# A change to a kernel

A Trainium2 kernel in raw Bass. Each change is traced through the code before it is run; then its result is given, and at the end why.

## The inputs

From the reference program:

~~~python
kernel_name = 'mk_flamingo_gated_d2_seqx_r8_f6c735'
~~~

The reference program's inputs, by name, type and shape:

~~~text
x: float32 [32, 64, 256]
ctx_512: float32 [32, 64, 64]
g_xattn: float32 [2]
g_ffn: float32 [2]
L0_xattn_q_norm_w: float32 [256]
L0_xattn_k_norm_w: float32 [64]
L0_xattn_w_out: float32 [256, 256]
L0_ffn_router_scale: float32 [256]
L0_ffn_gate_w: float32 [256, 8]
L0_ffn_gate_up: float32 [8, 256, 512]
L0_ffn_down: float32 [8, 256, 256]
L0_ffn_per_expert_scale: float32 [8]
L1_xattn_Wq: float32 [2048, 256]
L1_xattn_w_kc_q: float32 [16, 128, 192]
L1_xattn_w_kc_kv: float32 [16, 128, 64]
L1_xattn_W_qr: float32 [16, 192, 64]
L1_xattn_W_kr: float32 [16, 64, 64]
L1_xattn_Wo: float32 [256, 2048]
L1_ffn_gate_w: float32 [256, 768]
L1_ffn_up_w: float32 [256, 768]
L1_ffn_down_w: float32 [768, 256]
L1_ffn_gate_scale: float32 [768]
L1_ffn_up_scale: float32 [768]
L1_ffn_down_scale: float32 [256]
~~~

## The kernel

This version passes the check below. Parts that the changes do not touch are left out, as marked.

~~~python
import concourse.bass as bass
from concourse import mybir
from contextlib import ExitStack
FP32 = mybir.dt.float32
F32R = mybir.dt.float32r
BF16 = mybir.dt.bfloat16
I32 = mybir.dt.int32
U32 = mybir.dt.uint32
ALU = mybir.AluOpType
ACT = mybir.ActivationFunctionType
AX = mybir.AxisListType
B, S, C, DCTX = 32, 64, 256, 64
P = 128
NT = B * S // P
NBLK, TPB = NT // 4, 4
BT = TPB * P
CT = C // P
H, HD, KVH = 16, 16, 4
NE, ED = 8, 256
KD, DCQ, R = 128, 192, 64
# ... lines 21 to 30 left out
class Link:
    def __init__(self, eng, sem, base=0):
        self.eng, self.sem, self.base, self.n = eng, sem, base, 0
    def __call__(self, ins):
        ins.then_inc(self.sem, 1)
        self.n += 1
        self.eng.wait_ge(self.sem, self.base + self.n)
def rsqrt(nc, link, y, v, tmp):
    link(nc.vector.tensor_scalar(tmp.bitcast(I32), v.bitcast(I32), 1, None, ALU.logical_shift_right))
    estimate = 0x5F3759DF - (3 << 23) - (1 << 31)
    link(nc.vector.tensor_scalar(y.bitcast(I32), tmp.bitcast(I32), -1.0, float(estimate), ALU.mult, ALU.add))
    for i in range(3):
        link(nc.vector.scalar_tensor_tensor(tmp, v, 4.0 ** (3 - i), y, ALU.mult, ALU.mult))
        link(nc.vector.tensor_tensor(tmp, tmp, y, ALU.mult))
        link(nc.vector.scalar_tensor_tensor(y, tmp, -3.0, y, ALU.add, ALU.mult))
def split_passes(hi, lo):
    return ((hi[0], hi[1]), (lo[0], hi[1]), (hi[0], lo[1]))
def ln_rstd(nc, g, link, second_eps=None):
    bn, mean, var, d = g["bn"], g["mean"][:], g["var"][:], g["ta"][:, 0]
    link(nc.vector.tensor_tensor(d, bn[:, :, 1], bn[:, :, 4], ALU.subtract))
    link(nc.vector.tensor_tensor(var, bn[:, :, 2], bn[:, :, 5], ALU.add))
    nc.vector.tensor_tensor(mean, bn[:, :, 1], bn[:, :, 4], ALU.add)
# ... lines 53 to 55 left out
    link(nc.vector.scalar_tensor_tensor(var, d, 0.25, var, ALU.mult, ALU.add))
    v = g["ta"]
    if second_eps is None:
        link(nc.vector.tensor_scalar(v[:, 0], var, LN_EPS, None, ALU.add))
        rsqrt(nc, link, g["r"][:, 0], v[:, 0], g["tb"][:, 0])
    else:
        nc.vector.tensor_scalar(v[:, 0], var, LN_EPS, None, ALU.add)
        link(nc.vector.tensor_scalar(v[:, 1], var, 1.0 + second_eps, LN_EPS * second_eps, ALU.mult, ALU.add))
        rsqrt(nc, link, g["r"][:], v[:], g["tb"][:])
        link(nc.vector.tensor_tensor(v[:, 0], v[:, 0], g["r"][:, 0], ALU.mult))
        link(nc.vector.tensor_tensor(g["r2"][:], v[:, 0], g["r"][:, 1], ALU.mult))
def stack_kernel(nc, a, out):
    top = ExitStack()
    def scope(stack, phase=""):
        def sb(name, shape, dt=FP32):
            return stack.enter_context(nc.sbuf_tensor(phase + name, shape, dt))
        def pb(name, shape, dt=FP32):
            return stack.enter_context(nc.psum_tensor(phase + name, shape, dt))
        def sem(name):
            return stack.enter_context(nc.semaphore(phase + name))
        return sb, pb, sem
    with top:
        sb, _, _ = scope(top)
        g = {
            "x": sb("x_res", [P, NT, C]),
            "const": sb("const", [P, C_MASK]),
            "kvr": sb("kv_roped_dup", [P, B, DCTX]),
            "mhi": sb("m_hi", [P, CT, H * DCTX], F32R),
# ... lines 84 to 91 stand in the diff
            "dsg": sb("ffn_down_scale", [P, C]),
            "bn": sb("bn_stats", [P, NT, 6]),
            "mean": sb("mean", [P, NT]),
            "var": sb("variance", [P, NT]),
            "r": sb("rstd", [P, 2, NT]),
            "r2": sb("second_rstd", [P, NT]),
            "ta": sb("small_a", [P, 2, NT]),
            "tb": sb("small_b", [P, 2, NT]),
        }
        with ExitStack() as es:
            sbm, _, _ = scope(es)
            g["whi"] = sbm("moe_hi", [P, NE, 1536], F32R)
            g["wlo"] = sbm("moe_lo", [P, NE, 1536], F32R)
            with ExitStack() as es0:
# ... lines 106 to 108 left out
                g["kr"] = sb0("k_roped", [P, NT, DCTX])
# ... lines 110 to 124 left out
def setup_phase(nc, a, g, sb, pb, sem):
    ident = g["const"][:, C_ID:C_ID + P]
    ctx = sb("ctx_tok", [P, NT, DCTX])
    kn = sb("k_normed", [P, NT, DCTX])
    rk = sb("k_rstd", [P, NT])
    ms = sb("k_mean_sq", [P, NT])
    tmp = sb("newton", [P, NT])
    kt1 = sb("k_cos", [P, NT, DCTX])
    kt2 = sb("k_sin", [P, NT, DCTX])
# ... lines 134 to 140 left out
    gw = sb("router_w", [P, CT, NE])
    rsc = sb("router_scale", [P, CT])
    mask = sb("mask", [P, 512])
    ps_w = pb("ps_woutT", [P, 512])
# ... lines 145 to 148 left out
    with nc.Block() as block:
# ... lines 150 to 158 left out
        def _(act):
# ... lines 160 to 170 left out
            act.dma_start(gw[:], a["L0_ffn_gate_w"].rearrange("(t p) e -> p t e", p=P)).then_inc(s_small, 16)
# ... lines 172 to 180 left out
            act.activation(g["woutT"][:], ps_w[:], ACT.Copy)
# ... lines 182 to 184 left out
        def _(pe):
            pe.wait_ge(s_const, 16)
            pe.wait_ge(s_wo, 4 * 16)
            for g2 in range(2):
                for ot in range(2):
                    last = nc.tensor.transpose(ps_w[:, (2 * g2 + ot) * P:(2 * g2 + ot + 1) * P],
                                               wout[:, ot, g2 * P:(g2 + 1) * P], ident)
            last.then_inc(s_wt, 1)
        @block.vector
        def _(dve):
            link = Link(dve, s_v)
            dve.wait_ge(s_ctx, 16)
            link(nc.vector.tensor_tensor(kn[:], ctx[:], ctx[:], ALU.mult))
            link(nc.vector.tensor_reduce(ms[:], kn[:], AX.X, ALU.add))
            link(nc.vector.tensor_scalar(ms[:], ms[:], 1.0 / DCTX, RMS_EPS, ALU.mult, ALU.add))
# ... lines 200 to 203 left out
            for w, nh, cw, sw in ((qw, H, g["cqw"], g["sqw"]), (kw, KVH, ckw, skw)):
# ... lines 205 to 209 left out
            nc.vector.tensor_tensor(kt1[:], kn[:], bc(ckw[:], 1, NT), ALU.mult)
            k4, s4 = (v.rearrange("p t (h d) -> p t h d", d=HD) for v in (kn[:], kt2[:]))
            w4 = bc(skw[:].rearrange("p (h d) -> p h d", d=HD), 1, NT)
            nc.vector.tensor_tensor(s4[:, :, :, 0:8], k4[:, :, :, 8:16], w4[:, :, :, 0:8], ALU.mult)
            link(nc.vector.tensor_tensor(s4[:, :, :, 8:16], k4[:, :, :, 0:8], w4[:, :, :, 8:16], ALU.mult))
            link(nc.vector.tensor_tensor(g["kr"][:], kt1[:], kt2[:], ALU.add))
            nc.vector.tensor_copy(g["identb"][:], ident)
# ... lines 217 to 222 left out
            dve.wait_ge(s_small, 8 * 16)
            link(last)
            for t in range(CT):
                nc.vector.tensor_scalar(gw[:, t], gw[:, t], rsc[:, t:t + 1], float(C) ** -0.5,
# ... lines 227 to 234 stand in the diff
            ln_rstd(nc, g, link, RMS_EPS)
        @block.gpsimd
        def _(pool):
            link = Link(pool, s_g)
# ... lines 239 to 242 left out
            link(nc.gpsimd.tensor_tensor(g["kvr"][:, :, 0:32], g["ctxdup"][:, :, 32:64], bc(sin1[:, 0:32], 1, B), ALU.mult))
            link(nc.gpsimd.tensor_tensor(g["kvr"][:, :, 32:64], g["ctxdup"][:, :, 0:32], bc(sin1[:, 32:64], 1, B), ALU.mult))
            link(nc.gpsimd.tensor_tensor(g["kvr"][:], kv1[:], g["kvr"][:], ALU.add))
def attn0_phase(nc, a, g, sb, pb, sem):
    ident = g["const"][:, C_ID:C_ID + P]
    VW = HD + 1
    HH = H // 2
# ... lines 250 to 255 left out
    kbd = sb("k_blockdiag", [P, 4, 4, S])
    pr_ = sb("probs", [P, H, S])
    pT = sb("probsT", [P, H // 2, P])
    vbd = sb("v_blockdiag", [P, 2, KVH, 2 * VW])
    on = sb("heads_out", [P, H, HD])
    oT = sb("heads_outT", [P, 2, P])
    mx = sb("score_max", [P, H])
    rec = sb("sum_recip", [P, H])
    stage = sb("moe_stage", [P, 1536])
    ps_s = pb("ps_scores", [P, 2, 512])
    ps_pT = pb("ps_probsT", [P, H // 2, P])
    ps_qk = pb("ps_qkT", [P, 4, P])
    ps_o = pb("ps_heads", [P, 512])
    ps_oT = pb("ps_headsT", [P, 512])
    ps_y = pb("ps_y", [P, 512])
    pso = ps_o[:, 0:H * VW]
# ... lines 272 to 278 left out
    with nc.Block() as block:
        @block.sync
        def _(sp):
# ... lines 282 to 289 left out
            with sp.Fori(1, NE) as e:
# ... lines 291 to 293 left out
        def _(pool):
# ... lines 295 to 300 left out
            def repeat_k(t, first=False):
                if not first:
# ... lines 303 to 305 left out
            def values(t, first=False):
                if not first:
                    pool.wait_ge(s_pv, t)
                dst = vbd[:].rearrange("p b g (h w) -> p (b g) h w", w=VW)[:, :, :, 0:HD]
                src = g["ctxdup"][:, bass.ds(2 * t, 2), :].rearrange("p b (g d) -> p (b g) d", d=HD)
                nc.gpsimd.tensor_tensor(dst, bc(src, 2, 2), bc(bc(half, 1, 2 * KVH), 3, HD), ALU.mult).then_inc(s_vb, 1)
            def expert(e):
                pool.wait_ge(s_whi, e + 1)
                nc.gpsimd.tensor_tensor(g["wlo"][:, e, :], stage[:], g["whi"][:, e, :].bitcast(FP32),
                                        ALU.subtract).then_inc(s_wlo, 1)
            ones = vbd[:].rearrange("p b g (h w) -> p (b g) h w", w=VW)[:, :, :, HD]
            nc.gpsimd.tensor_copy(ones, bc(half, 1, 2 * KVH)).then_inc(s_v0, 1)
            repeat_k(0, first=True)
# ... lines 319 to 321 left out
            def step(t, first=False):
                repeat_k(t + 2)
                rotate(t + 2)
                values(t, first)
            step(0, first=True)
# ... lines 327 to 336 left out
        def _(dve):
            def rope_norm(t):
                nc.vector.tensor_scalar(qn[:], g["x"][:, t, :], g["mean"][:, bass.ds(t, 1)], g["r"][:, 1, bass.ds(t, 1)],
                                        ALU.subtract, ALU.mult).then_inc(s_qn, 1)
                dve.wait_ge(s_qn, t + 1)
                nc.vector.tensor_tensor(qc[:], qn[:], g["cqw"][:], ALU.mult).then_inc(s_qc, 1)
            def rope_sum(t, first=False):
                dve.wait_ge(s_qc, t + 1)
                dve.wait_ge(s_rot, 2 * (t + 1))
                if not first:
                    dve.wait_ge(s_qkT, t)
                nc.vector.tensor_tensor(qr[:], qc[:], qs[:], ALU.add).then_inc(s_qr, 1)
            def shift(t, j):
# ... lines 350 to 353 left out
                hs = slice(HH * j, HH * (j + 1))
                sv = ps_s[:, j].rearrange("p (h k) -> p h k", k=S)
                nc.vector.tensor_reduce(mx[:, hs], sv, AX.X, ALU.max).then_inc(s_mx, 1)
                dve.wait_ge(s_mx, n)
                nc.vector.tensor_tensor(pr_[:, hs], sv, bc(mx[:, hs], 2, S), ALU.subtract).then_inc(s_sh, 1)
# ... lines 359 to 364 left out
            def residual(t):
                dve.wait_ge(s_y, t + 1)
                nc.vector.scalar_tensor_tensor(g["x"][:, t, :], ps_y[:, 0:C], g["tg"][:, 0:1], g["x"][:, t, :],
                                               ALU.mult, ALU.add).then_inc(s_x, 1)
# ... lines 369 to 395 left out
        def _(act):
# ... lines 397 to 408 left out
            def probsT(t):
                act.wait_ge(s_pT, t + 1)
                nc.scalar.activation(pT[:], ps_pT[:], ACT.Copy).then_inc(s_pTe, 1)
            def headsT(t):
                act.wait_ge(s_oT, t + 1)
                nc.scalar.activation(oT[:], ps_oT[:, 0:2 * P], ACT.Copy).then_inc(s_oTe, 1)
            def expert(e):
                act.wait_ge(s_wl, 32 * (e + 1))
                nc.scalar.activation(g["whi"][:, e, :], stage[:], ACT.Copy).then_inc(s_whi, 1)
# ... lines 418 to 430 left out
            step(0, first=True)
# ... lines 432 to 439 left out
            step(15, scores=False, keys=False)
            headsT(15)
        @block.tensor
        def _(pe):
            def qkT(t):
# ... lines 445 to 447 left out
                for c in range(2):
                    nc.tensor.transpose(ps_qk[:, c], qr[:, c * P:(c + 1) * P], ident)
                for c in range(2):
                    last = nc.tensor.transpose(ps_qk[:, 2 + c], kr[:, c * P:(c + 1) * P], ident)
                last.then_inc(s_qkT, 1)
            def scores(t):
                pe.wait_ge(s_qkE, t + 1)
                for g2 in range(2):
                    nc.tensor.matmul(ps_s[:, g2], g["identb"][:], g["maskb"][:], start=True, stop=False,
                                     skip_group_check=True)
                    for b2 in range(2):
                        for ct in range(2):
                            o = ct * 256
                            last = nc.tensor.matmul(ps_s[64 * b2:64 * b2 + 64, g2, o:o + 256],
                                                    qT[64 * g2:64 * g2 + 64, ct, 64 * b2:64 * b2 + 64],
                                                    kbd[64 * g2:64 * g2 + 64, 2 * ct + b2],
                                                    start=False, stop=True, skip_group_check=True)
                    last.then_inc(s_sc, 1)
            def probsT(t):
                pe.wait_ge(s_pr, 2 * t + 2)
                for q in range(H // 2):
                    last = nc.tensor.transpose(ps_pT[:, q], pr_[:, 2 * q:2 * q + 2].rearrange("p h k -> p (h k)"), ident)
                last.then_inc(s_pT, 1)
            def heads(t):
                pe.wait_ge(s_pTe, t + 1)
                pe.wait_ge(s_vb, t + 1)
                for b2 in range(2):
                    for q in range(H // 2):
                        kvh = 2 * ((q // 2) % 2) + q // 4
                        last = nc.tensor.matmul(pso[64 * b2:64 * b2 + 64, q * 2 * VW:(q + 1) * 2 * VW],
                                                pT[:, q, 64 * b2:64 * b2 + 64], vbd[:, b2, kvh],
                                                start=True, stop=True)
                last.then_inc(s_pv, 1)
            def headsT(t):
                pe.wait_ge(s_on, t + 1)
                ov = on[:].rearrange("p (c h) d -> p c (h d)", c=2)
                for c in range(2):
                    last = nc.tensor.transpose(ps_oT[:, c * P:(c + 1) * P], ov[:, c], ident)
# ... lines 486 to 491 left out
            def step(t, first=False, next_scores=True, keys=True):
                probsT(t)
                if not first:
                    headsT(t - 1)
                if next_scores:
                    scores(t + 1)
                if not first:
# ... lines 499 to 504 left out
            scores(0)
            qkT(1)
            step(0, first=True)
            with pe.Fori(1, NT - 2) as t:
                step(t)
            step(NT - 2, keys=False)
            step(NT - 1, next_scores=False, keys=False)
            headsT(NT - 1)
            project(NT - 1)
def moe_phase(nc, a, g, sb, pb, sem):
    ident = g["const"][:, C_ID:C_ID + P]
    y = sb("y", [P, TPB, C])
    yhi = sb("yT_hi", [P, CT, BT], F32R)
    ylo = sb("yT_lo", [P, CT, BT], F32R)
    gl = sb("gelu", [P, 2, BT])
    ac = sb("act", [P, 2, BT])
    ahi = sb("act_hi", [P, 2, 2, BT], F32R)
    alo = sb("act_lo", [P, 2, 2, BT], F32R)
    lg = sb("logits", [P, TPB, NE])
    pb_ = sb("router_probs", [P, TPB, NE])
# ... lines 525 to 530 left out
    c0 = sb("comb0", [P, TPB, NE])
    c1 = sb("comb1", [P, TPB, NE])
    comb = sb("comb", [P, TPB, NE])
# ... lines 534 to 545 left out
    ps_g = [pb(f"ps_gate{f}", [P, BT]) for f in range(2)]
    ps_u = [pb(f"ps_up{f}", [P, BT]) for f in range(2)]
    ps_t = pb("ps_yT", [P, CT, BT])
    ps_d = pb("ps_down", [P, TPB, C])
    s_v = sem("dve_step")
    s_yn, s_yt, s_yh, s_yl = sem("y_normed"), sem("y_transposed"), sem("y_hi"), sem("y_lo")
    s_lg, s_rx, s_re = sem("logits_ready"), sem("router_shifted"), sem("router_exp")
    s_gu, s_gl, s_ac, s_ah, s_al = sem("gate_up_ready"), sem("gelu_ready"), sem("act_ready"), sem("act_hi"), sem("act_lo")
# ... lines 554 to 560 stand in the diff
        @block.sync
        def _(sp):
            def load(gr):
                hs = bass.ds(GH * gr, GH)
                hk = bass.ds(KD * GH * gr, KD * GH)
                sp.dma_start(wkcq[:], a["L1_xattn_w_kc_q"][hs].rearrange("h k q -> k h q")).then_inc(s_wl, 16)
                for t in range(2):
                    src = a["L1_xattn_W_qr"][hs, 96 * t:96 * t + 96, :].rearrange("h q r -> q h r")
                    sp.dma_start(wqr[:, t], src).then_inc(s_wl, 16)
                sp.dma_start(wkr[:], a["L1_xattn_W_kr"][hs].rearrange("h d r -> d h r")).then_inc(s_wl, 16)
                src = a["L1_xattn_Wq"].rearrange("(h k) c -> k h c", k=KD)[:, hs, :]
                sp.dma_start(wq[:], src).then_inc(s_wl, 16)
                sp.dma_start(wkv[:], a["L1_xattn_w_kc_kv"][hs].rearrange("h k d -> k h d")).then_inc(s_wl, 16)
                src = a["L1_xattn_Wo"].rearrange("(t o) n -> o t n", o=P)[:, :, hk]
                sp.dma_start(wo[:], src).then_inc(s_wl, 16)
# ... lines 576 to 580 left out
        def _(dve):
            def normed(k):
                for u in range(TPB):
                    t = TPB * k + u
                    nc.vector.tensor_scalar(y[:, u], g["x"][:, t, :], g["mean"][:, bass.ds(t, 1)], g["r"][:, 0, bass.ds(t, 1)],
                                            ALU.subtract, ALU.mult).then_inc(s_yn, 1)
            def low(k):
                dve.wait_ge(s_yh, k + 1)
                nc.vector.tensor_tensor(ylo[:], ps_t[:], yhi[:].bitcast(FP32), ALU.subtract).then_inc(s_yl, 1)
            def shift(k):
# ... lines 591 to 601 stand in the diff
                link(nc.vector.tensor_tensor(pb_[:], pb_[:], bc(m4[:], 2, NE), ALU.mult))
                dve.sem_inc(s_pw, 1)
                for u in range(TPB):
                    last = nc.vector.max(top8[:, u], pb_[:, u])
                link(last)
                link(nc.vector.tensor_tensor(s4[:], top8[:, :, 0], top8[:, :, 1], ALU.add))
# ... lines 608 to 613 left out
                link(nc.vector.reciprocal(m4[:], s4[:]))
                link(nc.vector.tensor_tensor(tw[:], top8[:, :, 0:2], bc(m4[:], 2, 2), ALU.mult))
                iota = bc(g["const"][:, C_IOTA:C_IOTA + NE], 1, TPB)
                for c, j in ((c0, 0), (c1, 1)):
# ... lines 618 to 624 stand in the diff
            def mix(k, e):
                for u in range(TPB):
                    t = TPB * k + u
                    if u % 2 == 0:
                        dve.wait_ge(s_dn, 2 * NE * k + (2 * e + u // 2 + 1))
                    if e:
                        dve.wait_ge(s_mix, TPB * NE * k + (TPB * (e - 1) + u + 1))
                    nc.vector.scalar_tensor_tensor(g["x"][:, t, :], ps_d[:, u], comb[:, u, e:e + 1], g["x"][:, t, :],
                                                   ALU.mult, ALU.add).then_inc(s_mix, 1)
            def statistics(k):
                for u in range(TPB):
                    t = TPB * k + u
                    dve.wait_ge(s_mix, TPB * NE * k + (TPB * (NE - 1) + u + 1))
                    nc.vector.bn_stats(g["bn"][:, t, :], g["x"][:, t, :])
            def products(k, e):
                n = MT * k + (e + 1)
                if e == 0:
                    dve.wait_ge(s_mt, n)
                    nc.vector.tensor_copy(kcqT, ps_t[0:96].rearrange("p t (h k) -> p t h k", h=GH)).then_inc(s_me, 1)
                elif e == 1:
                    dve.wait_ge(s_mt, n)
                    nc.vector.tensor_copy(a1T[:], ps_t[:, 0, 0:2 * KD].rearrange("p (h k) -> p h k", h=2)).then_inc(s_me, 1)
                elif e == 3:
                    dve.wait_ge(s_mt, n)
                    nc.vector.tensor_copy(a2[:], ps_t[:, :, 0:2 * DCTX].rearrange("p h (q d) -> p h q d", q=2)).then_inc(s_me, 1)
                elif e == 4:
                    dve.wait_ge(s_me, ME * k + 6)
                    nc.vector.tensor_tensor(g["mlo"][:, :, bass.ds(k * 256, 256)], ps_t[:, 0].rearrange("p (t n) -> p t n", t=CT),
                                            g["mhi"][:, :, bass.ds(k * 256, 256)].bitcast(FP32),
                                            ALU.subtract).then_inc(s_me, 1)
            def act_(k, e, f):
                m = 2 * NE * k + (2 * e + f + 1)
                if not isinstance(m, int):
                    m = dve.snap(m)
                dve.wait_ge(s_gl, m)
                nc.vector.tensor_tensor(ac[:, f], gl[:, f], ps_u[f][:], ALU.mult).then_inc(s_ac, 1)
                dve.wait_ge(s_ah, m)
                nc.vector.tensor_tensor(alo[:, e % 2, f], ac[:, f], ahi[:, e % 2, f].bitcast(FP32),
                                        ALU.subtract).then_inc(s_al, 1)
            def block_(k, last=False):
                for e in range(NE - 1):
                    act_(k, e + 1, 0)
                    act_(k, e + 1, 1)
                    if e == NE - 2 and not last:
# ... lines 669 to 673 left out
                if last:
                    mix(k, NE - 1)
                else:
                    shift(k + 1)
                    act_(k + 1, 0, 0)
                    router(k + 1)
                    act_(k + 1, 0, 1)
                    mix(k, NE - 1)
                statistics(k)
                if not last:
                    weights(k + 1)
# ... lines 685 to 694 stand in the diff
            block_(NBLK - 1, last=True)
        @block.scalar
        def _(act):
            def high(k):
                act.wait_ge(s_yt, k + 1)
                nc.scalar.activation(yhi[:], ps_t[:], ACT.Copy).then_inc(s_yh, 1)
            def router(k):
                act.wait_ge(s_rx, k + 1)
                nc.scalar.activation(pb_[:], lg[:], ACT.Exp).then_inc(s_re, 1)
            def products(k, e):
                n = MT * k + (e + 1)
                if e == 1:
                    act.wait_ge(s_mt, n)
                    nc.scalar.activation(krT[:], ps_t[:, 1, 0:2 * DCTX], ACT.Copy).then_inc(s_me, 1)
                elif e == 2:
                    act.wait_ge(s_mt, n)
                    nc.scalar.activation(woT, ps_t[:].rearrange("p t (h c) -> p (t h) c", h=2), ACT.Copy).then_inc(s_me, 1)
                elif e == 4:
                    act.wait_ge(s_mt, n)
                    nc.scalar.activation(g["pm"][:, bass.ds(k * 2, 2), :], ps_t[:, 1].rearrange("p (t n) -> p t n", t=2), ACT.Copy)
                    nc.scalar.activation(g["mhi"][:, :, bass.ds(k * 256, 256)], ps_t[:, 0].rearrange("p (t n) -> p t n", t=CT),
                                         ACT.Copy).then_inc(s_me, 1)
            def act_(k, e):
                for f in range(2):
                    m = 2 * NE * k + (2 * e + f + 1)
                    if not isinstance(m, int):
                        m = act.snap(m)
                    act.wait_ge(s_gu, m)
                    nc.scalar.activation(gl[:, f], ps_g[f][:], ACT.Gelu).then_inc(s_gl, 1)
                    act.wait_ge(s_ac, m)
                    nc.scalar.activation(ahi[:, e % 2, f], ac[:, f], ACT.Copy).then_inc(s_ah, 1)
            def block_(k, last=False):
                for e in range(NE - 1):
                    act_(k, e + 1)
                    products(k, e)
                if not last:
                    high(k + 1)
# ... lines 732 to 739 stand in the diff
        @block.tensor
        def _(pe):
            whi, wlo = g["whi"], g["wlo"]
            def yT(k):
                for u in range(TPB):
                    pe.wait_ge(s_yn, TPB * k + (u + 1))
                    for c in range(CT):
                        last = nc.tensor.transpose(ps_t[:, c, u * P:(u + 1) * P], y[:, u, c * P:(c + 1) * P], ident)
                last.then_inc(s_yt, 1)
# ... lines 749 to 759 stand in the diff
                    if not first:
                        pe.wait_ge(s_ac, 2 * NE * k + 2 * (e - 1) + (f + 1))
                    for ps, o in ((ps_g[f], f * P), (ps_u[f], ED + f * P)):
                        for j, (w, yy) in enumerate(split_passes((whi, yhi), (wlo, ylo))):
                            for c in range(CT):
                                last = nc.tensor.matmul(ps[:], w[:, e, c * 512 + o:c * 512 + o + P], yy[:, c],
                                                        start=(j + c == 0), stop=(j == 2 and c == 1))
                    last.then_inc(s_gu, 1)
            def down(k, e, first=False):
                pe.wait_ge(s_al, 2 * NE * k + 2 * (e + 1))
                for u in range(TPB):
                    if not first and u % 2 == 0:
                        pe.wait_ge(s_mix, TPB * NE * k + TPB * (e - 1) + (u + 2))
                    for j, (w, aa) in enumerate(split_passes((whi, ahi), (wlo, alo))):
# ... lines 774 to 776 left out
                                                    start=(j + f == 0), stop=(j == 2 and f == 1))
                    if u % 2:
                        last.then_inc(s_dn, 1)
            def products(k, e):
                heads = [(h, h // 2, h % 2) for h in range(GH)]
                if e == 0:
                    pe.wait_ge(s_wl, 16 * LOADS * (k + 1))
                    for t in range(2):
                        for h in range(GH):
                            last = nc.tensor.transpose(ps_t[0:96, t, h * KD:(h + 1) * KD],
                                                       wkcq[:, h, 96 * t:96 * t + 96], ident)
                elif e == 1:
                    pe.wait_ge(s_me, ME * k + 1)
                    for h, pr, h2 in heads:
                        for t in range(2):
                            nc.tensor.matmul(ps_t[64 * h2:64 * h2 + 64, 0, pr * KD:(pr + 1) * KD],
                                                    wqr[:, t, h], kcqT[:, t, h], start=(t == 0), stop=(t == 1))
                    for pr in range(2):
                        last = nc.tensor.transpose(ps_t[:, 1, pr * DCTX:(pr + 1) * DCTX],
                                                   wkr[:, 2 * pr:2 * pr + 2, :].rearrange("p h r -> p (h r)"),
                                                   ident[0:DCTX, 0:DCTX])
                elif e == 2:
                    pe.wait_ge(s_me, ME * k + 3)
                    for h in range(GH):
                        for ot in range(2):
                            o = (h % 2) * C + ot * P
                            last = nc.tensor.transpose(ps_t[:, h // 2, o:o + P], wo[:, ot, h * KD:(h + 1) * KD], ident)
                elif e == 3:
                    pe.wait_ge(s_me, ME * k + 4)
                    for h, pr, h2 in sorted(heads, key=lambda v: v[2]):
                        last = nc.tensor.matmul(ps_t[:, h2, pr * DCTX:(pr + 1) * DCTX], a1T[64 * h2:64 * h2 + 64, pr],
                                                krT[64 * h2:64 * h2 + 64, pr], start=True, stop=True)
                elif e == 4:
                    pe.wait_ge(s_me, ME * k + 5)
                    for h, pr, h2 in heads:
                        nc.tensor.matmul(ps_t[64 * h2:64 * h2 + 64, 1, pr * C:(pr + 1) * C], wkv[:, h], woT[:, h],
                                         start=True, stop=True)
                    for ct in range(CT):
                        for h, pr, h2 in heads:
                            o = (ct * GH + h) * DCTX
                            last = nc.tensor.matmul(ps_t[:, 0, o:o + DCTX], wq[:, h, ct * P:(ct + 1) * P], a2[:, h2, pr],
# ... lines 818 to 821 left out
            def block_(k, first=False, last=False):
                for e in range(NE):
                    if e + 1 < NE:
                        up(k, e + 1)
                        products(k, e)
                    elif not last:
                        logits(k + 1)
                        up(k + 1, 0)
                    if e == NE - 2 and not last:
                        pe.wait_ge(s_me, ME * (k + 1))
# ... lines 832 to 839 stand in the diff
            block_(NBLK - 1, last=True)
def attn1_phase(nc, a, g, sb, pb, sem):
    ident = g["const"][:, C_ID:C_ID + P]
    NP = H // 2
    HH = H // 2
# ... lines 845 to 853 stand in the diff
    mx = sb("score_max", [P, H])
    sm = sb("prob_sum", [P, H])
    rec = sb("sum_recip", [P, H])
    raw = sb("ffn_raw", [P, 3 * 1536])
    QN = 3 * 1536 // NBLK
    p2 = sb("power_of_two", [P, QN])
    rnd = sb("rounded", [P, QN])
    ps_s = pb("ps_scores", [P, 2, 512])
# ... lines 862 to 872 stand in the diff
                                   sem("ctx_in_sbuf"), sem("y_ready"))
    s_x, s_yf = sem("x_updated"), sem("y_bank_free")
    QSTEPS = 6
    with nc.Block() as block:
        @block.sync
        def _(sp):
            for j, (name, t) in enumerate((("L1_ffn_gate_w", 2), ("L1_ffn_up_w", 2), ("L1_ffn_down_w", 6))):
# ... lines 880 to 882 left out
        def _(pool):
            half = g["const"][:, C_HALF:C_HALF + 2]
            def keys(t, u, first=False):
                if not first:
                    pool.wait_ge(s_c, t - (TPB - 1))
# ... lines 888 to 893 stand in the diff
                for u in range(TPB):
                    keys(TPB * k + u, u)
        @block.vector
        def _(dve):
            def const_or_snap(n):
                return n if isinstance(n, int) else dve.snap(n)
            def normed(k):
                for u in range(TPB):
                    t = TPB * k + u
                    nc.vector.tensor_scalar(y[:, u], g["x"][:, t, :], g["mean"][:, bass.ds(t, 1)], g["r"][:, 0, bass.ds(t, 1)],
                                            ALU.subtract, ALU.mult).then_inc(s_yn, 1)
            def low(k):
                dve.wait_ge(s_yh, k + 1)
                nc.vector.tensor_tensor(ylo[:], ps_c[:], yhi[:].bitcast(FP32), ALU.subtract).then_inc(s_yl, 1)
            def ffn_weights(k):
                link = Link(dve, s_q8, k * QSTEPS)
# ... lines 910 to 912 left out
                link(nc.vector.tensor_tensor(rnd[:], w, p2[:], ALU.add))
                link(nc.vector.tensor_tensor(rnd[:], rnd[:], p2[:], ALU.subtract))
                link(nc.vector.tensor_scalar(p2[:], rnd[:], OVERFLOW, 0.0, ALU.mult, ALU.mult))
                link(nc.vector.tensor_tensor(g["wq8"][:, bass.ds(k * QN, QN)], rnd[:], p2[:], ALU.add))
                assert link.n == QSTEPS
            def shift(t, j):
                n = const_or_snap(2 * t + (j + 1))
                hs = slice(HH * j, HH * (j + 1))
                sv = ps_s[:, j].rearrange("p (h k) -> p h k", k=S)
# ... lines 922 to 924 left out
                nc.vector.tensor_tensor(z[:, hs], sv, bc(mx[:, hs], 2, S), ALU.subtract).then_inc(s_sh, 1)
            def normalise(t, j):
                n = const_or_snap(2 * t + (j + 1))
                hs = slice(HH * j, HH * (j + 1))
                dve.wait_ge(s_ex, n)
                nc.vector.tensor_reduce(sm[:, hs], z[:, hs], AX.X, ALU.add).then_inc(s_sum, 1)
# ... lines 931 to 933 left out
                nc.vector.tensor_tensor(z[:, hs], z[:, hs], bc(rec[:, hs], 2, S), ALU.mult).then_inc(s_pr, 1)
            def residual(t):
                n = const_or_snap(t + 1)
                dve.wait_ge(s_y, n)
                nc.vector.scalar_tensor_tensor(g["x"][:, t, :], ps_y[:, 0:C], g["tg"][:, 1:2], g["x"][:, t, :],
                                               ALU.mult, ALU.add).then_inc(s_x, 1)
# ... lines 940 to 951 left out
                            normalise(t + 1, j)
                    residual(t)
                    if u == 1 and not last:
                        normed(k + 1)
# ... lines 956 to 961 stand in the diff
            for j in range(2):
                shift(0, j)
                normalise(0, j)
            with dve.Fori(0, NBLK - 1) as k:
# ... lines 966 to 968 left out
        def _(act):
            def high(k):
                act.wait_ge(s_yt, k + 1)
                nc.scalar.activation(yhi[:], ps_c[:], ACT.Copy).then_inc(s_yh, 1)
# ... lines 973 to 982 stand in the diff
            def exps(t, j):
                act.wait_ge(s_sh, 2 * t + (j + 1))
                hs = slice(HH * j, HH * (j + 1))
                nc.scalar.activation(z[:, hs], z[:, hs], ACT.Exp).then_inc(s_ex, 1)
            def ctxT(t):
                act.wait_ge(s_c, t + 1)
                nc.scalar.activation(cT[:].rearrange("p q b s -> p b q s"), ps_c[:].rearrange("p b (q s) -> p b q s", q=NP),
                                     ACT.Copy).then_inc(s_ce, 1)
            def block_(k, last=False):
                for u in range(TPB):
# ... lines 993 to 995 left out
                    if u == 2 and not last:
                        high(k + 1)
                    if u == 3 and not last:
                        queries(k + 1)
# ... lines 1000 to 1015 stand in the diff
        @block.tensor
        def _(pe):
            def yT(k):
                for u in range(TPB):
                    pe.wait_ge(s_yn, TPB * k + (u + 1))
                    for c in range(CT):
                        last = nc.tensor.transpose(ps_c[:, c, u * P:(u + 1) * P], y[:, u, c * P:(c + 1) * P], ident)
                last.then_inc(s_yt, 1)
            def queries(k):
                for p in range(NP):
                    if p >= 2:
                        pe.wait_ge(s_qe, NP * k + (p - 1))
                    for j, (w, yy) in enumerate(split_passes((g["mhi"], yhi), (g["mlo"], ylo))):
                        for c in range(CT):
# ... lines 1030 to 1046 stand in the diff
                for p in range(NP):
                    last = nc.tensor.transpose(ps_pT[:, p], z[:, 2 * p:2 * p + 2].rearrange("p h k -> p (h k)"), ident)
                last.then_inc(s_pT, 1)
            def ctxT(t, u):
                pe.wait_ge(s_pTe, t + 1)
                for b2 in range(2):
                    last = nc.tensor.matmul(ps_c[:, b2], kvbd[u][:, b2], pT[:, :, 64 * b2:64 * b2 + 64],
                                            start=True, stop=True)
                last.then_inc(s_c, 1)
            def project(t):
                pe.wait_ge(s_ce, t + 1)
                pe.wait_ge(s_yf, t + 1)
                for p in range(NP):
                    last = nc.tensor.matmul(ps_y[:, 0:C], cT[:, p].rearrange("p b s -> p (b s)"), g["pm"][:, p],
                                            start=(p == 0), stop=(p == NP - 1))
                last.then_inc(s_y, 1)
            def block_(k, last=False):
                for u in range(TPB):
                    t = TPB * k + u
                    more = not (last and u == TPB - 1)
                    un = (u + 1) % TPB
                    probsT(t)
                    if u == 2 and not last:
                        yT(k + 1)
                    if u == 3 and not last:
# ... lines 1072 to 1096 stand in the diff
def ffn_phase(nc, a, g, out, sb, pb, sem):
    ident = g["const"][:, C_ID:C_ID + P]
    wg, wu, wd = (g["wq8"][:, j * 1536:(j + 1) * 1536] for j in range(3))
    y = sb("y", [P, TPB, C])
    yhi = sb("yT_hi", [P, CT, BT], F32R)
    ylo = sb("yT_lo", [P, CT, BT], F32R)
    sg = sb("silu", [P, 2, BT])
    ac = sb("act", [P, 2, BT])
    ahi = sb("act_hi", [P, FT, BT], F32R)
    alo = sb("act_lo", [P, FT, BT], F32R)
    ot = sb("scaled", [P, TPB, C])
    ps_g = [pb(f"ps_gate{f}", [P, BT]) for f in range(2)]
    ps_u = [pb(f"ps_up{f}", [P, BT]) for f in range(2)]
    ps_t = pb("ps_yT", [P, CT, BT])
    ps_d = pb("ps_down", [P, TPB, C])
    s_v = sem("dve_step")
    s_yn, s_yt, s_yh, s_yl = sem("y_normed"), sem("y_transposed"), sem("y_hi"), sem("y_lo")
    s_gu, s_sg, s_ac, s_ah, s_al = sem("gate_up_ready"), sem("silu_ready"), sem("act_ready"), sem("act_hi"), sem("act_lo")
    s_dn, s_sc, s_x, s_out = sem("down_ready"), sem("scaled"), sem("x_final"), sem("stored")
    with nc.Block() as block:
        @block.sync
        def _(sp):
            ov = out.rearrange("(t b) s c -> t (b s) c", b=2)
            with sp.Fori(0, NT) as t:
                sp.wait_ge(s_x, t + 1)
                sp.dma_start(ov[bass.ds(t, 1)].rearrange("t p c -> (t p) c"), g["x"][:, t, :]).then_inc(s_out, 16)
            sp.wait_ge(s_out, 16 * NT)
        @block.vector
        def _(dve):
            def normed(k):
                for u in range(TPB):
                    t = TPB * k + u
                    nc.vector.tensor_scalar(y[:, u], g["x"][:, t, :], g["mean"][:, bass.ds(t, 1)], g["r"][:, 0, bass.ds(t, 1)],
                                            ALU.subtract, ALU.mult).then_inc(s_yn, 1)
            def low(k):
                dve.wait_ge(s_yh, k + 1)
                nc.vector.tensor_tensor(ylo[:], ps_t[:], yhi[:].bitcast(FP32), ALU.subtract).then_inc(s_yl, 1)
            def block_(k, last=False):
                for f in range(FT):
# ... lines 1136 to 1140 left out
                    nc.vector.tensor_tensor(alo[:, f], ac[:, f % 2], ahi[:, f].bitcast(FP32), ALU.subtract).then_inc(s_al, 1)
# ... lines 1142 to 1150 left out
                for u in range(TPB):
                    t = TPB * k + u
                    dve.wait_ge(s_sc, TPB * k + (u + 1))
                    nc.vector.tensor_tensor(g["x"][:, t, :], g["x"][:, t, :], ot[:, u], ALU.add).then_inc(s_x, 1)
            ln_rstd(nc, g, Link(dve, s_v))
# ... lines 1156 to 1161 left out
        def _(act):
            def high(k):
                act.wait_ge(s_yt, k + 1)
                nc.scalar.activation(yhi[:], ps_t[:], ACT.Copy).then_inc(s_yh, 1)
            def block_(k, last=False):
                for f in range(FT):
# ... lines 1168 to 1171 left out
                    nc.scalar.activation(ahi[:, f], ac[:, f % 2], ACT.Copy).then_inc(s_ah, 1)
# ... lines 1173 to 1179 left out
        def _(pe):
            def yT(k):
                for u in range(TPB):
                    pe.wait_ge(s_yn, TPB * k + (u + 1))
                    for c in range(CT):
                        last = nc.tensor.transpose(ps_t[:, c, u * P:(u + 1) * P], y[:, u, c * P:(c + 1) * P], ident)
                last.then_inc(s_yt, 1)
            def block_(k, last=False):
                for f in range(FT):
                    if f >= 2:
                        pe.wait_ge(s_ac, FT * k + (f - 1))
                    if f == 0:
                        pe.wait_ge(s_yl, k + 1)
                    for ps, w in ((ps_g[f % 2], wg), (ps_u[f % 2], wu)):
                        for j, yy in enumerate((yhi, ylo)):
                            for c in range(CT):
                                last_ = nc.tensor.matmul(ps[:], w[:, c * FI + f * P:c * FI + (f + 1) * P], yy[:, c],
# ... lines 1197 to 1201 left out
                for u in range(TPB):
                    for f in range(FT):
                        for j, aa in enumerate((ahi, alo)):
# ... lines 1205 to 1252 left out
~~~

## The check

Each version is built for the chip and then run in the instruction-level simulator with its race detector on. The run must end, and the outputs must be finite and agree with the reference within bounds. A version can fail by a data race, a semaphore race, a deadlock, NaN or inf, wrong values, a read of memory that it has not written, or a refusal by the build. The simulator fills memory that was never written with NaN and refuses most reads of bytes that still belong to an earlier tile.

## Change 1, to the kernel above

~~~diff
--- before.py
+++ after.py
@@ -84,8 +84,7 @@
             "mlo": sb("m_lo", [P, CT, H * DCTX], F32R),
             "pm": sb("p_out", [P, H // 2, C]),
             "tg": sb("tanh_gates", [P, 4]),
-            "gwhi": sb("router_hi", [P, CT, NE], F32R),
-            "gwlo": sb("router_lo", [P, CT, NE], F32R),
+            "gws": sb("router_hi_lo", [P, CT, 2, NE], F32R),
             "pes": sb("expert_scale", [P, NE]),
             "fgs": sb("ffn_gate_scale", [P, FT]),
             "fus": sb("ffn_up_scale", [P, FT]),
@@ -227,8 +226,9 @@
                                         ALU.mult, ALU.mult).then_inc(s_v, 1)
             link.n += CT
             dve.wait_ge(s_v, link.n)
-            link(nc.vector.tensor_copy(g["gwhi"][:], gw[:]))
-            nc.vector.tensor_tensor(g["gwlo"][:], gw[:], g["gwhi"][:].bitcast(FP32), ALU.subtract)
+            hi, lo = g["gws"][:, :, 0], g["gws"][:, :, 1]
+            link(nc.vector.tensor_copy(hi, gw[:]))
+            nc.vector.tensor_tensor(lo, gw[:], hi.bitcast(FP32), ALU.subtract)
             dve.wait_ge(s_tg, 1)
             nc.vector.tensor_scalar(g["pes"][:], g["pes"][:], g["tg"][:, 2:3], None, ALU.mult)
             nc.vector.tensor_scalar(g["dsg"][:], g["dsg"][:], g["tg"][:, 3:4], None, ALU.mult)
@@ -554,7 +554,7 @@
     s_dn, s_mix = sem("down_ready"), sem("mixed")
     s_rt, s_pw, s_wl = sem("router_step"), sem("router_wait"), sem("weights_loaded")
     s_mt, s_me = sem("products_ready"), sem("products_read")
-    STEPS = 18
+    STEPS = 20
     LOADS = 7
     MT, ME = 5, 7
     with nc.Block() as block:
@@ -591,11 +591,14 @@
                 link = Link(dve, s_rt, k * STEPS)
                 r2 = bc(g["r2"][:, bass.ds(TPB * k, TPB)], 2, NE)
                 dve.wait_ge(s_lg, k + 1)
-                link(nc.vector.tensor_tensor(lg[:], ps_t[:, 0, 0:TPB * NE].rearrange("p (u e) -> p u e", e=NE), r2, ALU.mult))
+                lv = ps_t[:, 0, 0:TPB * 2 * NE].rearrange("p (u j e) -> p j u e", j=2, e=NE)
+                link(nc.vector.tensor_tensor(c1[:], lv[:, 0], r2, ALU.mult))
+                link(nc.vector.tensor_tensor(lg[:], lv[:, 1], r2, ALU.mult))
+                link(nc.vector.tensor_tensor(lg[:], lg[:], c1[:], ALU.add))
                 link(nc.vector.tensor_reduce(m4[:], lg[:], AX.X, ALU.max))
                 nc.vector.tensor_tensor(lg[:], lg[:], bc(m4[:], 2, NE), ALU.subtract).then_inc(s_rx, 1)
             def router(k):
-                link = Link(dve, s_rt, k * STEPS + 2)
+                link = Link(dve, s_rt, k * STEPS + 4)
                 dve.wait_ge(s_re, k + 1)
                 link(nc.vector.tensor_reduce(s4[:], pb_[:], AX.X, ALU.add))
                 link(nc.vector.reciprocal(m4[:], s4[:]))
@@ -618,7 +621,7 @@
                     link(nc.vector.tensor_tensor(c[:], iota, bc(ixf[:, :, j], 2, NE), ALU.is_equal))
                     link(nc.vector.tensor_tensor(c[:], c[:], bc(tw[:, :, j], 2, NE), ALU.mult))
                 link(nc.vector.tensor_tensor(c0[:], c0[:], c1[:], ALU.add))
-                assert link.n == STEPS - 3, link.n
+                assert link.n == STEPS - 5, link.n
             def weights(k):
                 nc.vector.tensor_tensor(comb[:], c0[:], bc(g["pes"][:], 1, TPB), ALU.mult).then_inc(s_rt, 1)
                 dve.wait_ge(s_rt, STEPS * (k + 1))
@@ -685,10 +688,10 @@
             ln_rstd(nc, g, Link(dve, s_v), ROUTER_EPS)
             normed(0)
             low(0)
+            act_(0, 0, 0)
+            act_(0, 0, 1)
             shift(0)
-            act_(0, 0, 0)
             router(0)
-            act_(0, 0, 1)
             weights(0)
             with dve.Fori(0, NBLK - 1) as k:
                 block_(k)
@@ -732,8 +735,8 @@
                     router(k + 1)
                     act_(k + 1, 0)
             high(0)
+            act_(0, 0)
             router(0)
-            act_(0, 0)
             with act.Fori(0, NBLK - 1) as k:
                 block_(k)
             block_(NBLK - 1, last=True)
@@ -749,11 +752,11 @@
             def logits(k):
                 pe.wait_ge(s_yl, k + 1)
                 for u in range(TPB):
-                    parts = [(yy, ww) for yy in (yhi, ylo) for ww in (g["gwhi"], g["gwlo"])]
-                    for j, (yy, ww) in enumerate(parts):
+                    for j, yy in enumerate((yhi, ylo)):
                         for c in range(CT):
-                            last = nc.tensor.matmul(ps_t[:, 0, u * NE:(u + 1) * NE], yy[:, c, u * P:(u + 1) * P], ww[:, c],
-                                                    start=(j + c == 0), stop=(j == 3 and c == 1))
+                            last = nc.tensor.matmul(ps_t[:, 0, u * 2 * NE:(u + 1) * 2 * NE], yy[:, c, u * P:(u + 1) * P],
+                                                    g["gws"][:, c].rearrange("p j e -> p (j e)"),
+                                                    start=(j + c == 0), stop=(j + c == 2))
                 last.then_inc(s_lg, 1)
             def up(k, e, first=False):
                 for f in range(2):
@@ -832,8 +835,9 @@
                         yT(k + 1)
                     down(k, e, first and e == 0)
             yT(0)
+            pe.wait_ge(s_yl, 1)
+            up(0, 0, first=True)
             logits(0)
-            up(0, 0, first=True)
             block_(0, first=True)
             with pe.Fori(1, NBLK - 1) as k:
                 block_(k)
@@ -845,9 +849,9 @@
     y = sb("y", [P, TPB, C])
     yhi = sb("yT_hi", [P, CT, BT], F32R)
     ylo = sb("yT_lo", [P, CT, BT], F32R)
-    qt = sb("q_tilT", [P, NP, BT])
+    qt = sb("q_tilT_blockdiag", [P, H, TPB, 2, S])
     kvbd = [sb(f"kv_blockdiag{u}", [P, 2, P]) for u in range(TPB)]
-    kvbT = sb("kv_blockdiagT", [P, 2, P])
+    kvT = sb("kvT", [P, NT, S])
     z = sb("probs", [P, H, S])
     pT = sb("probsT", [P, NP, P])
     cT = sb("ctxT", [P, NP, 2, S])
@@ -862,11 +866,10 @@
     ps_pT = pb("ps_probsT", [P, NP, P])
     ps_c = pb("ps_ctxT", [P, 2, 512])
     ps_y = pb("ps_y", [P, 512])
-    ps_k = pb("ps_kvT", [P, 512])
     s_v, s_raw, s_q8 = sem("dve_step"), sem("raw_loaded"), sem("fp8_step")
     s_yn, s_yt, s_yh, s_yl = sem("y_normed"), sem("y_transposed"), sem("y_hi"), sem("y_lo")
     s_q, s_qe = sem("q_ready"), sem("q_in_sbuf")
-    s_kb, s_kT, s_kTe = sem("kv_ready"), sem("kv_transposed"), sem("kvT_in_sbuf")
+    s_kb, s_kT, s_kTe, s_q0 = sem("kv_ready"), sem("kv_transposed"), sem("kvT_in_sbuf"), sem("q_zeroed")
     s_sc, s_mx, s_sh, s_ex, s_sum, s_rec, s_pr = (sem("scores_ready"), sem("max_ready"), sem("scores_shifted"),
                                                   sem("exp_ready"), sem("sum_ready"), sem("recip_ready"), sem("probs_ready"))
     s_pT, s_pTe, s_c, s_ce, s_y = (sem("probs_transposed"), sem("probsT_in_sbuf"), sem("ctx_ready"),
@@ -888,6 +891,7 @@
                 src = g["kvr"][:, bass.ds(2 * t, 2), :]
                 nc.gpsimd.tensor_tensor(kvbd[u][:].rearrange("p b (h d) -> p b h d", h=2), bc(src, 2, 2),
                                         bc(bc(half, 1, 2), 3, DCTX), ALU.mult).then_inc(s_kb, 1)
+            nc.gpsimd.memset(qt[:, HH:H], 0.0).then_inc(s_q0, 1)
             for u in range(TPB):
                 keys(u, u, first=True)
             with pool.Fori(1, NBLK) as k:
@@ -956,6 +960,7 @@
             dve.sem_inc(s_yf, 1)
             ln_rstd(nc, g, Link(dve, s_v))
             normed(0)
+            nc.vector.memset(qt[:, 0:HH], 0.0).then_inc(s_q0, 1)
             low(0)
             dve.wait_ge(s_raw, 48)
             ffn_weights(0)
@@ -973,10 +978,11 @@
             def queries(k):
                 for p in range(NP):
                     act.wait_ge(s_q, NP * k + (p + 1))
-                    nc.scalar.activation(qt[:, p], ps_c[:, p % 2], ACT.Copy).then_inc(s_qe, 1)
-            def kvT(t):
-                act.wait_ge(s_kT, t + 1)
-                nc.scalar.activation(kvbT[:], ps_k[:, 0:2 * P], ACT.Copy).then_inc(s_kTe, 1)
+                    for h2 in range(2):
+                        for b in range(2):
+                            src = ps_c[64 * h2:64 * h2 + 64, p % 2].rearrange("p (u b s) -> p u b s", u=TPB, b=2)[:, :, b]
+                            last = nc.scalar.activation(qt[64 * b:64 * b + 64, 2 * p + h2, :, b], src, ACT.Copy)
+                    last.then_inc(s_qe, 1)
             def probsT(t):
                 act.wait_ge(s_pT, t + 1)
                 nc.scalar.activation(pT[:], ps_pT[:], ACT.Copy).then_inc(s_pTe, 1)
@@ -1000,16 +1006,15 @@
                     if more:
                         exps(t + 1, 0)
                     ctxT(t)
-                    if not (last and u >= 2):
-                        kvT(t + 2)
                     if more:
                         exps(t + 1, 1)
+            act.wait_ge(s_kT, 1)
+            nc.scalar.activation(kvT[:].rearrange("p (q t) s -> p q (t s)", q=NP), ps_pT[:], ACT.Copy).then_inc(s_kTe, 1)
             high(0)
+            act.wait_ge(s_q0, 2)
             queries(0)
-            kvT(0)
             exps(0, 0)
             exps(0, 1)
-            kvT(1)
             with act.Fori(0, NBLK - 1) as k:
                 block_(k)
             block_(NBLK - 1, last=True)
@@ -1030,17 +1035,11 @@
                             last = nc.tensor.matmul(ps_c[:, p % 2], w[:, c, p * P:(p + 1) * P], yy[:, c],
                                                     start=(j + c == 0), stop=(j == 2 and c == 1))
                     last.then_inc(s_q, 1)
-            def kvT(t, u):
-                pe.wait_ge(s_kb, t + 1)
-                for b2 in range(2):
-                    last = nc.tensor.transpose(ps_k[:, b2 * P:(b2 + 1) * P], kvbd[u][:, b2], ident)
-                last.then_inc(s_kT, 1)
-            def scores(u, j):
-                for p in range(4 * j, 4 * j + 4):
-                    for b2 in range(2):
-                        c = u * P + 64 * b2
-                        last = nc.tensor.matmul(ps_s[64 * b2:64 * b2 + 64, j, (p % 4) * P:(p % 4 + 1) * P],
-                                                qt[:, p, c:c + 64], kvbT[:, b2], start=True, stop=True)
+            def scores(t, u, j):
+                for h in range(HH * j, HH * (j + 1)):
+                    last = nc.tensor.matmul(ps_s[:, j, (h % HH) * S:(h % HH + 1) * S],
+                                            qt[:, h, u].rearrange("p b s -> p (b s)"), kvT[:, t],
+                                            start=True, stop=True)
                 last.then_inc(s_sc, 1)
             def probsT(t):
                 pe.wait_ge(s_pr, 2 * t + 2)
@@ -1072,25 +1071,24 @@
                         queries(k + 1)
                         pe.wait_ge(s_qe, NP * (k + 2))
                     if more:
-                        pe.wait_ge(s_kTe, t + 2)
-                        scores(un, 0)
+                        scores(t + 1, un, 0)
                     if u == 2 and not last:
                         pe.wait_ge(s_yl, k + 2)
                     ctxT(t, u)
                     if more:
-                        scores(un, 1)
-                    if not (last and u >= 2):
-                        kvT(t + 2, (u + 2) % TPB)
+                        scores(t + 1, un, 1)
                     project(t)
+            for t in range(NT):
+                last = nc.tensor.transpose(ps_pT[:, t // 2, (t % 2) * S:(t % 2 + 1) * S],
+                                           g["kvr"][0:S, 2 * t:2 * t + 2].rearrange("p b d -> p (b d)"), ident[0:S, 0:S])
+            last.then_inc(s_kT, 1)
             yT(0)
             pe.wait_ge(s_yl, 1)
             queries(0)
-            kvT(0, 0)
             pe.wait_ge(s_kTe, 1)
             pe.wait_ge(s_qe, NP)
-            scores(0, 0)
-            scores(0, 1)
-            kvT(1, 1)
+            scores(0, 0, 0)
+            scores(0, 0, 1)
             with pe.Fori(0, NBLK - 1) as k:
                 block_(k)
             block_(NBLK - 1, last=True)
~~~

### Trace

1. The hunks, in order.
 - Globals: `gwhi`/`gwlo` become one `gws` [P, CT, 2, NE], the same bytes.
 - Setup: the router hi/lo writes go to slices of `gws`.
 - MoE: `STEPS` 18 to 20.
 - DVE `shift`: two PSUM reads of bank 0 of `ps_t`, through `c1` and `lg`; `router` base +4; assert `STEPS - 5`.
 - DVE prologue: both `act_(0, 0, f)` now precede `shift(0)`.
 - ACT prologue: `act_(0, 0)` before `router(0)`.
 - PE `logits`: 16 columns per u, four matmuls per group.
 - PE prologue: `up(0, 0)` before `logits(0)`, with a wait on `s_yl`.
 - attn1: `qt` becomes block-diagonal [P, H, TPB, 2, S], `kvbT` becomes `kvT` [P, NT, S], `ps_k` goes, `s_q0` is new.
 - Pool and DVE memset the halves of `qt`.
 - ACT `queries` makes four copies per p; ACT and PE `kvT(t)` go; `scores` takes t; a PE prologue transposes `kvr` into `ps_pT`.

2. Router weights. `link(nc.vector.tensor_copy(hi, gw[:]))` completes before `lo` is computed from `hi`. Both are [P, 2, 8] views stepping 16 elements. `g["gws"][:, c]` is 16 contiguous F32R columns. Both halves are written before the MoE block. This closes.

3. Logits arithmetic. For u=0 the output is columns 0:16, for u=3 columns 48:64, all in bank 0. `start` holds at j=0, c=0, and `stop=(j + c == 2)` holds only at j=1, c=1. The groups run one after another, so the bit clearing by a later start does not break a closed group. `lv` views (u j e) as j u e: `lv[:, 0]` is the hi product, `lv[:, 1]` the lo product. Their scaled sum equals the old four-part sum.

4. Step counts. `shift` makes 4 linked steps (c1, lg, add, max). `router` starts at +4 and asserts 15, reaching 19; `weights` adds 1, giving 20, and waits for `STEPS * (k + 1)`. At k=1 the base is 20, at k=3 it is 60. `c1` is overwritten by `shift(k+1)` only after the linked `c0 + c1` of router k. This closes.

5. MoE prologue progress. PE: `yT(0)`, wait `s_yl` 1, `up(0, 0, first=True)` incrementing `s_gu` to 2, then `logits(0)`. ACT: gelu f=0, wait `s_ac` 1, high copy, then f=1. DVE follows the same order in `act_(0, 0, 0)` and `act_(0, 0, 1)`. Then `shift(0)` increments `s_rx`, which ACT `router(0)` awaits. There is no cycle.

6. Question: what keeps PE from overwriting the logits before `shift(0)` has read them? The next writer of `ps_t` is `products(0, 0)`, whose transposes write `ps_t[0:96, t, ...]`, including bank 0, columns 0:512. Before it PE runs `up(0, 1)`, waiting `s_ac` at 2*0 + f + 1, so 1 and 2, and then `pe.wait_ge(s_wl, 16 * LOADS * (k + 1))`, so 112. Before the change DVE ran `shift(0)` first, and its links completed both `ps_t` work and the reduction before `act_(0, 0, 0)` raised `s_ac` to 1. The wait on `s_ac` thus carried the ordering.
 Now `s_ac` reaches 2 inside `act_(0, 0, 1)`, before DVE waits for `s_lg` in `shift(0)`. Nothing PE waits for follows the reads of `lv[:, 0]` and `lv[:, 1]`. The weight loads counted by `s_wl` are DMAs into SBUF; the lines of the sync engine that call `load` are left out. On the printed lines the DVE read and the PE write of the same partitions and bank are unordered. Twelve matmuls of `up(0, 1)` per f make the read likely to be earlier in time, but that is duration, not order. The Trainium skill's PSUM page asks for a semaphore guard by bank and quadrant between engines.

7. Loop trips of the same pair. In `block_` DVE still runs `shift(k + 1)` before `act_(k + 1, 0, 0)`, so at k+1=1 and k+1=3 `s_ac` follows the reads. Only the prologue is open in this place.

8. kvT in attn1. Sixteen transposes of `kvr[0:64, 2t:2t+2]`, [64, 128] to [128, 64], fill `ps_pT` slots t//2, half t%2. Slot 7, second half is t=15. ACT waits `s_kT` 1 and copies to `kvT` with q=8, t=2, matching the layout. PE waits `s_kTe` 1 before scores, hence before `probsT(0)` overwrites `ps_pT`. `kvr` was written in the setup phase. This closes.

9. Block-diagonal queries. The source [64, TPB, S] at partitions 64*h2 goes to `qt[64b:64b+64, 2p+h2, :, b]`, equal in shape. The other half of each b must be zero: Pool writes heads 8:16, DVE heads 0:8, each incrementing `s_q0`, and ACT waits 2 before `queries(0)`. PE then waits `s_qe` 8. ACT is strict FIFO, so the increment on the fourth copy covers the earlier three. For k+1, `s_q` is raised after PE has issued the scores of u=3 of block k, and matmuls complete in order. The scores contract (b, d) against `kvT[:, t]`, giving (b, s) rows by 64 keys, the old result. `qt` at 32 KiB per partition raises phase space by about 19 KiB; the total cannot be formed from the printed declarations.

10. Waits that went with the removed PE `kvT`. It held `pe.wait_ge(s_kb, t + 1)`. Pool writes `kvbd[u]` with `.then_inc(s_kb, 1)`. `kvbd` is still read: `ctxT(t, u)` does `nc.tensor.matmul(ps_c[:, b2], kvbd[u][:, b2], ...)` after only `pe.wait_ge(s_pTe, t + 1)`. Does another wait cover it? PE `yT` waits `s_yn`, `queries` `s_qe`, `scores` none, `probsT` `s_pr`, `project` `s_ce` and `s_yf`, `block_` `s_qe` and `s_yl`, and the prologue `s_yl`, `s_kTe`, `s_qe`. None waits for `s_kb`. `s_q0` is incremented by the Pool memset, which precedes `keys(0, 0)`, so it orders none of the four keys.

11. Trips of that pair. t=0: the Pool write of `kvbd[0]` and the PE read in `ctxT(0, 0)` are unordered. t=4: Pool waits `s_c` 1, rewrites `kvbd[0]`, and PE reads it in `ctxT(4, 0)` with no wait on that rewrite. t=15: the same for `kvbd[3]`. The reverse direction, read before rewrite, is still held by `pool.wait_ge(s_c, t - (TPB - 1))`. Writes to `kvbd` are ordinarily finished much earlier in time, so the values would probably be right, but the order is missing on every trip.

12. Weighing. First met is the `ps_t` pair of step 6: `shift(0)` reading against `products(0, 0)` writing. The `kvbd` pair of step 10 follows in attn1 and stands independently on all sixteen tiles. Neither blocks progress, and arithmetic and counts close. The forecast is a failure reported by the race detector as a data race.

Verdict before the run: it fails with a data race (chance of passing: 4 in 100).

### Result

The version failed with a data race.

~~~text
PsumBankConflict: PSUM bank conflict (core 0): PE WRITE(moe_ps_yT) and the earlier DVE READ(moe_ps_yT) both use PSUM bank 4, partitions 0-31, and nothing orders them: the earlier instruction is DVE instruction #280 and engine PE is only synchronized with DVE instructions through #277.
Prior Instruction I-1000 : DVE TensorTensor wait:S[moe_router_step]>=1 out=[dt.float32@moe_logits_set:[[32, 128], [1, 32]]] in=[dt.float32@moe_ps_yT_set+8:[[1024, 128], [16, 4], [1, 8]], dt.float32@second_rstd_set:[[16, 128], [1, 4], [0, 8]]] op=AluOpType.mult  update:S[moe_router_step]++1
Current Instruction I-2006 :  PE Matmult wait:S[moe_weights_loaded]>=112 out=[dt.float32@moe_ps_yT_set:[[1024, 96], [1, 128]]] in=[dt.float32@const_set:[[302, 128], [1, 128]], dt.float32@moe_w_kc_q_set:[[768, 128], [1, 96]]] start_tensor_calc=True stop_tensor_calc=True is_transpose=True tile_size=(128, 128) tile_position=(0, 0) 
~~~

## Trying a fix

Step 6 found it: DVE #280 is the `lv[:, 1]` read in `shift(0)`; PE, synchronized through #277, writes bank 4 in `products(0, 0)`. PE needs `s_rt` at 2, keeping the new prologue order. Step 10's missing `s_kb` wait, the same slip, returns in `ctxT`.

~~~diff
--- before.py
+++ after.py
@@ -839,4 +839,5 @@
             up(0, 0, first=True)
             logits(0)
+            pe.wait_ge(s_rt, 2)
             block_(0, first=True)
             with pe.Fori(1, NBLK - 1) as k:
@@ -1048,4 +1049,5 @@
                 last.then_inc(s_pT, 1)
             def ctxT(t, u):
+                pe.wait_ge(s_kb, t + 1)
                 pe.wait_ge(s_pTe, t + 1)
                 for b2 in range(2):
~~~

Both reads of `lv` complete before `s_rt` reaches 2, and `shift(0)` needs only `yT(0)`, `up(0, 0)` and `logits(0)` from PE, so the wait can end. Pool raises `s_kb` once per tile and waits for `s_c` at t - 3, so `ctxT` forms no cycle and is ordered on all sixteen tiles. Later increments of both semaphores come from one engine each, after the counted ones. A fault hidden in attn1 or in left-out lines remains the main risk. Chance of passing: 87 in 100.

The patched version passed the check.

The pass bears out that the patched version orders both pairs; it was not run on a chip. `pe.wait_ge(s_rt, 2)` cures the `ps_t` fault but gives more order than needed: `up(0, 1)`, which does not write `ps_t`, now waits for both reads too. The new prologue order stays. The `s_kb` wait cures the `kvbd` pair by the code, though no run showed that pair alone.

## Why change 1 failed

The PSUM page of the Trainium skill asks for a semaphore guard by bank and quadrant between engines. Before the change DVE ran `shift(0)` ahead of `act_(0, 0, 0)`, so the PE wait on `s_ac` in `up(0, 1)` followed the read and protected the bank. The change raises `s_ac` to 2 before `shift(0)`, so the same wait no longer follows the reads of `lv`.

A chip could be harmed too. The PSUM page says that TensorE writing while VectorE reads the same bank and quadrant raises `PSUM_COLLISION`, and colliding reads mostly return wrong data. A late read would find transposed weights instead of logits. Whether the two would meet on a chip is not run.

The trace in hindsight. The forecast was right, and step 6 decided it: the message names exactly the pair found there. Step 6's "likely to be earlier in time" and step 11's similar remark are timing guesses, and the verdict did not use them.

Steps 10 and 11 named a second fault, `kvbd` read without a wait on `s_kb`. The reported run stopped earlier and does not confirm it. The patched version does not have it, because `ctxT` there begins with `pe.wait_ge(s_kb, t + 1)`.

To carry over. When code is reordered so that a semaphore is raised before a read instead of after it, check that each later writer of that buffer, or in PSUM of that bank and quadrant, is still ordered after the read. When a helper is removed, check whether its waits also guarded buffers that other code still reads.
